# A change to a kernel

A Trainium2 kernel in Tile. Each change is traced through the code before it is run; then its result is given, and at the end why.

## The reference

~~~python
import numpy as np
import jax
import jax.numpy as jnp
def _softmax(x, axis=-1):
    return jax.nn.softmax(x, axis=axis)
def _gelu(x):
    return jax.nn.gelu(x, approximate=True)
def _silu(x):
    return jax.nn.silu(x)
def _sigmoid(x):
    return jax.nn.sigmoid(x)
def _layernorm(x, axis=-1, eps=1e-05):
    m = jnp.mean(x, axis=axis, keepdims=True)
    v = jnp.var(x, axis=axis, keepdims=True)
    return (x - m) / jnp.sqrt(v + eps)
def _scatter_add(tgt, idx, src, axis=0):
    return tgt.at[idx].add(src)
def _segment_sum(src, seg, n):
    return jax.ops.segment_sum(src, seg, n)
kernel_name = 'mk_prb_d1_jaxref_r4_eb16c9'
def setup_inputs(seed: int=0):
    np.random.seed(seed)
    _w = jnp.asarray
    def _L0_attn_setup():
        import jax, jax.numpy as jnp
        import numpy as np
        D_MODEL = 256
        STATE_DIM = 64
        BATCH = 4
        SEQ_LEN = 1024
        key = jax.random.key(seed)
        k_u, k_B, k_C = jax.random.split(key, 3)
        u = jax.random.normal(k_u, (BATCH, SEQ_LEN, D_MODEL), dtype=jnp.float32)
        log_lambda = jnp.linspace(2.94, 4.6, STATE_DIM, dtype=jnp.float32)
        B_w = jax.random.normal(k_B, (STATE_DIM, D_MODEL), dtype=jnp.float32) / np.sqrt(D_MODEL)
        C_w = jax.random.normal(k_C, (D_MODEL, STATE_DIM), dtype=jnp.float32) / np.sqrt(STATE_DIM)
        D = jnp.ones((D_MODEL,), dtype=jnp.float32)
        return {'u': u, 'log_lambda': log_lambda, 'B_w': B_w, 'C_w': C_w, 'D': D}
    _L0_attn_in = _L0_attn_setup()
    def _L0_ffn_setup():
        import jax, jax.numpy as jnp
        import numpy as np
        B, S, D, E, F = (4, 512, 256, 8, 1024)
        MIN_CAPACITY = 4
        def _make_waff():
            g = D // E
            scale = E / D
            w = np.zeros((E, D), np.float32)
            for i in range(E):
                w[i, i * g:(i + 1) * g] = scale
            return jnp.asarray(w)
        key = jax.random.key(seed)
        ks = jax.random.split(key, 6)
        inputs = jax.random.normal(ks[0], (B, S, D), dtype=jnp.float32)
        W1 = jax.random.normal(ks[1], (E, D, F), dtype=jnp.float32) * (1.0 / np.sqrt(D))
        b1 = jnp.zeros((E, F), dtype=jnp.float32)
        W2 = jax.random.normal(ks[2], (E, F, D), dtype=jnp.float32) * (1.0 / np.sqrt(F))
        b2 = jnp.zeros((E, D), dtype=jnp.float32)
        return {'inputs': inputs, 'waff': _make_waff(), 'W1': W1, 'b1': b1, 'W2': W2, 'b2': b2, 'affinity_threshold': jnp.float32(0.5)}
    _L0_ffn_in = _L0_ffn_setup()
    _d = {'L0_attn_u': _L0_attn_in['u'], 'L0_attn_log_lambda': _L0_attn_in['log_lambda'], 'L0_attn_B_w': _L0_attn_in['B_w'], 'L0_attn_C_w': _L0_attn_in['C_w'], 'L0_attn_D': _L0_attn_in['D'], 'L0_ffn_waff': _L0_ffn_in['waff'], 'L0_ffn_W1': _L0_ffn_in['W1'], 'L0_ffn_b1': _L0_ffn_in['b1'], 'L0_ffn_W2': _L0_ffn_in['W2'], 'L0_ffn_b2': _L0_ffn_in['b2'], 'L0_ffn_affinity_threshold': _L0_ffn_in['affinity_threshold']}
    _x0 = _d['L0_attn_u']
    _d['L0_attn_u'] = jax.random.normal(jax.random.fold_in(jax.random.key(seed), 1), (16, 512, 256), dtype=_x0.dtype)
    del _x0
    return _d
def reference(L0_attn_u, L0_attn_log_lambda, L0_attn_B_w, L0_attn_C_w, L0_attn_D, L0_ffn_waff, L0_ffn_W1, L0_ffn_b1, L0_ffn_W2, L0_ffn_b2, L0_ffn_affinity_threshold):
    def _L0_attn_ref(u, log_lambda, B_w, C_w, D):
        import jax, jax.numpy as jnp
        import numpy as np
        D_MODEL = 256
        STATE_DIM = 64
        BATCH = 4
        SEQ_LEN = 1024
        batch, seq_len, d = u.shape
        Bu = jnp.einsum('bld,nd->bln', u, B_w)
        lam = jax.nn.sigmoid(log_lambda)
        t = jnp.arange(seq_len, dtype=lam.dtype)
        kernel = lam[None, :] ** t[:, None]
        fft_len = 1
        while fft_len < 2 * seq_len:
            fft_len *= 2
        K_hat = jnp.fft.rfft(kernel, n=fft_len, axis=0)
        Bu_hat = jnp.fft.rfft(Bu, n=fft_len, axis=1)
        h_hat = K_hat[None, :, :] * Bu_hat
        h = jnp.fft.irfft(h_hat, n=fft_len, axis=1)[:, :seq_len, :]
        y = jnp.einsum('bln,dn->bld', h, C_w) + D * u
        return y
    def _L0_ffn_ref(inputs, waff, W1, b1, W2, b2, affinity_threshold):
        import jax, jax.numpy as jnp
        import numpy as np
        B, S, D, E, F = (4, 512, 256, 8, 1024)
        MIN_CAPACITY = 4
        def _make_waff():
            g = D // E
            scale = E / D
            w = np.zeros((E, D), np.float32)
            for i in range(E):
                w[i, i * g:(i + 1) * g] = scale
            return jnp.asarray(w)
        num = jnp.einsum('bsd,ed->bse', inputs, waff)
        x_norm = jnp.linalg.norm(inputs, axis=-1, keepdims=True)
        w_norm = jnp.linalg.norm(waff, axis=-1)
        aff = num / (x_norm * w_norm[None, None, :] + 1e-09)
        router_probs = jax.nn.softmax(aff, axis=-1)
        cap = jnp.floor(S * jax.nn.sigmoid(aff.mean() - affinity_threshold)).astype(jnp.int32)
        cap = jnp.minimum(jnp.maximum(cap, MIN_CAPACITY), S)
        tcr = jax.nn.one_hot(jnp.argmax(router_probs, axis=-1), E, dtype=inputs.dtype)
        order = jnp.argsort(-aff, axis=1)
        ranks = jnp.argsort(order, axis=1)
        ecr = (ranks < cap).astype(inputs.dtype)
        dispatch = tcr * ecr
        masks = jnp.moveaxis(dispatch, -1, 0)
        def body(acc, expert):
            W1e, b1e, W2e, b2e, me = expert
            xi = inputs * me[..., None]
            h = jax.nn.gelu(xi @ W1e + b1e, approximate=False)
            return (acc + (h @ W2e + b2e), None)
        out, _ = jax.lax.scan(body, jnp.zeros_like(inputs), (W1, b1, W2, b2, masks))
        return out
    x = L0_attn_u
    xn = _layernorm(x, axis=-1)
    x = x + _L0_attn_ref(xn, L0_attn_log_lambda, L0_attn_B_w, L0_attn_C_w, L0_attn_D) + _L0_ffn_ref(xn, L0_ffn_waff, L0_ffn_W1, L0_ffn_b1, L0_ffn_W2, L0_ffn_b2, L0_ffn_affinity_threshold)
    return x
_drawn_inputs = setup_inputs
def setup_inputs(seed=0):
    import zlib
    import numpy as np
    out = dict(_drawn_inputs(seed))
    spreads = {'L0_attn_D': (1.0, 0.2), 'L0_ffn_b1': (0.0, 0.302), 'L0_ffn_b2': (0.0, 0.1)}
    factors = {}
    for name, (base, spread) in spreads.items():
        noise = np.random.default_rng([zlib.crc32(name.encode()), seed]).standard_normal(out[name].shape)
        drawn = base * np.exp(spread * noise) if base else spread * noise
        out[name] = jnp.asarray(drawn.astype(out[name].dtype))
    for name, factor in factors.items():
        out[name] = (out[name] * factor).astype(out[name].dtype)
    return out
~~~

## The kernel

This version passes the check below. Parts that the changes do not touch are left out, as marked.

~~~python
from contextlib import ExitStack
import concourse.bass as bass
import concourse.tile as tile
from concourse import mybir
from concourse._compat import with_exitstack
from concourse.masks import make_identity
F32 = mybir.dt.float32
BF16 = mybir.dt.bfloat16
I32 = mybir.dt.int32
AF = mybir.ActivationFunctionType
ALU = mybir.AluOpType
AX = mybir.AxisListType
P = 128
B, S, D = 16, 512, 256
NS = 64
NE = 8
NF = 1024
NC = S // P
NT = B * NC
NTOK = B * S
ND = D // P
NFC = NF // P
HB = B // 2
HT = NT // 2
HTOK = NTOK // 2
PAIR = 2 * P
NP1 = 9
NP2 = (NTOK - NP1 * PAIR) // PAIR
NSING = NE
NG2 = NP2 + NSING
NHI1 = 2 * NP1
NHI2 = 2 * NP2 + NSING
WROW = ND * NF + NFC * D + NFC
NST = 4
ROW = NST + D
FAR = 16384.0
BIG = 8192.0
LN_EPS = 1e-5
AFF_EPS = 1e-9
MIN_CAPACITY = 4.0
CH = 8
# ... lines 42 to 57 left out
):
    nc = tc.nc
    PSUM = bass.MemoryType.PSUM
    dram = ctx.enter_context(tc.tile_pool(name="dram", bufs=1, space=bass.MemoryType.DRAM))
    row_d = dram.tile([NTOK, ROW], F32, name="row_d")
    z_d = dram.tile([NE, D], F32, name="z_d")
    x_rows = x.rearrange("b s d -> (b s) d")
    const = ctx.enter_context(tc.tile_pool(name="const", bufs=1))
    wpool = ctx.enter_context(tc.tile_pool(name="wpool", bufs=3))
    xsp = ctx.enter_context(tc.tile_pool(name="xs", bufs=3))
    hid = ctx.enter_context(tc.tile_pool(name="hid", bufs=2))
    held = ctx.enter_context(tc.tile_pool(name="held", bufs=NP1))
    ps_x = ctx.enter_context(tc.tile_pool(name="ps_x", bufs=1, space=PSUM))
    ps_h = ctx.enter_context(tc.tile_pool(name="ps_h", bufs=2, space=PSUM))
    ps_o = ctx.enter_context(tc.tile_pool(name="ps_o", bufs=1, space=PSUM))
    front_pools = ExitStack()
    fcon = front_pools.enter_context(tc.tile_pool(name="fcon", bufs=1))
    ident = const.tile([P, P], F32, name="ident")
    make_identity(nc, ident)
    ones = const.tile([P, P], F32, name="ones")
    nc.gpsimd.memset(ones, 1.0)
    wcat = fcon.tile([P, ND, NS + NE], F32, name="wcat")
    cw_sb = fcon.tile([P, D], F32, name="cw_sb")
    d_sb = const.tile([P, D], F32, name="d_sb")
    lam = const.tile([P, 1], F32, name="lam")
    thr_sb = const.tile([P, 1], F32, name="thr_sb")
    b1_sb = const.tile([P, NE, NFC], F32, name="b1_sb")
    b2_sb = const.tile([NE, D], F32, name="b2_sb")
# ... lines 86 to 94 left out
    def iota(pattern, name, mult=0, base=0, dt=F32):
        t = const.tile([P] + [n for _, n in pattern], dt, name=name)
        nc.gpsimd.iota(t, pattern, base=base, channel_multiplier=mult, allow_small_or_imprecise_dtypes=True)
        return t
# ... lines 99 to 101 left out
    ones_s = const.tile([P, S], F32, name="ones_s")
    nc.vector.memset(ones_s, 1.0)
    lam_all = fcon.tile([P, S], F32, name="lam_all")
    nc.vector.tensor_scalar(lam_all, ones_s, lam, None, ALU.mult)
    wide = fcon.tile([P, 2, ND, P], F32, name="wide")
    nc.vector.memset(wide, 0.0)
    wmean = fcon.tile([P, NS + NE], F32, name="wmean")
    wn = const.tile([P, NE], F32, name="wn")
    with tc.tile_pool(name="ps_w", bufs=1, space=PSUM) as ps_w:
        pw = ps_w.tile([P, 2, NS + NE], F32, name="pw")
        for dc in range(ND):
            nc.tensor.matmul(out=pw[:, 0, :], lhsT=ones, rhs=wcat[:, dc, :], start=(dc == 0), stop=(dc == ND - 1))
        nc.vector.tensor_scalar(wmean, pw[:, 0, :], -1.0 / D, None, ALU.mult)
        for dc in range(ND):
            nc.vector.tensor_add(wide[:, 0, dc, 0 : NS + NE], wcat[:, dc, :], wmean)
            nc.vector.tensor_add(wide[:, 1, dc, NS : 2 * NS], wcat[:, dc, :NS], wmean[:, :NS])
            nc.vector.tensor_add(wide[:, 1, dc, 0:NE], wcat[:, dc, NS:], wmean[:, NS:])
        wsq = fcon.tile([P, ND, NE], F32, name="wsq")
# ... lines 120 to 122 left out
        wss = const.tile([P, NE], F32, name="wss")
        nc.vector.tensor_copy(wss, pw[:, 1, :NE])
        wr = const.tile([P, NE], F32, name="wr")
        nc.scalar.activation(wn, wss, AF.Sqrt)
        nc.vector.tensor_scalar_max(wr, wn, 1e-30)
        nc.vector.reciprocal(wr, wr)
        nc.vector.tensor_mul(wr, wr, wss)
        nc.vector.tensor_add(wn, wn, wr)
        nc.vector.tensor_scalar_mul(wn, wn, 0.25 * D**0.5)
# ... lines 132 to 135 left out
    ones_b = const.tile([P, P], BF16, name="ones_b")
    nc.vector.tensor_copy(ones_b, ones)
    tri = const.tile([P, P], BF16, name="tri")
# ... lines 139 to 141 left out
    vals = const.tile([P, 2, HT, 2], BF16, name="vals")
# ... lines 143 to 145 left out
    v_f = const.tile([P, 1], F32, name="v_f")
# ... lines 147 to 150 left out
    for hf in range(2):
        nc.vector.tensor_copy(vals5[:, hf, :, :, 0], u_i.unsqueeze(2).to_broadcast([P, NC, HB]))
        nc.vector.tensor_scalar(vals5[:, hf, :, :, 1], v_t[:, hf, :, :], v_f, None, ALU.add)
    mvr = const.tile([P, B, NC, NST], F32, name="mvr")
    nc.gpsimd.memset(mvr, 0.0)
    numr = const.tile([P, S], F32, name="numr")
    aff = const.tile([P, 2, NC, HB, NE], F32, name="aff")
    disp = const.tile([P, 2, HT, NE], BF16, name="disp")
    rank = const.tile([P, 2, NE, HT], F32, name="rank")
    lo1 = const.tile([P, NT, P], BF16, name="lo1")
    pt1 = const.tile([P, HT, 2, NHI1], BF16, name="pt1")
    lo = const.tile([P, 2, HT], F32, name="lo")
    n1 = const.tile([P, NE], F32, name="n1")
    p1 = const.tile([P, NE], F32, name="p1")
    inv1 = const.tile([P, NHI1], I32, name="inv1")
    inv1n = const.tile([P, NHI1], I32, name="inv1n")
    inv_g = const.tile([P, NHI2], I32, name="inv_g")
    inv_s = const.tile([P, NHI2], I32, name="inv_s")
    gei1 = const.tile([P, NP1], I32, name="gei1")
    gei2 = const.tile([P, NG2], I32, name="gei2")
    mslot1 = const.tile([P, NHI1], F32, name="mslot1")
    mslot2 = const.tile([P, NHI2], F32, name="mslot2")
    call = const.tile([P, D], F32, name="call")
    NQ = B // 2
    xts, x4s, burs, hTs, halfs, prss = {}, {}, {}, {}, {}, {}
    def load(q, xt2=None, x4=None):
        xt2 = xt2 or fin.tile([P, 2, ND, S], F32, name="xt2", bufs=2)
        nc.sync.dma_start(out=xt2, in_=xt[q].rearrange("p (h dc s) -> p h dc s", h=2, dc=ND))
        xts[q] = xt2
        for h in range(2):
            t = x4[h] if x4 else fin.tile([P, NC, D], F32, name="x4", bufs=4)
            nc.sync.dma_start(out=t, in_=x[2 * q + h].rearrange("(p c) d -> p c d", p=P))
            x4s[q, h] = t
    def project(q):
        bur = burs[q] = held.tile([P, S], F32, name="bur", tag="y")
        for h in range(2):
            pb = ps_f.tile([P, S], F32, name="pb", tag="f")
            m = P if h else NS + NE
            for dc in range(ND):
                nc.tensor.matmul(
# ... lines 191 to 198 left out
            npart = fin.tile([P, S], F32, name="npart", bufs=2)
            nc.scalar.copy(npart[nrow : nrow + NE, :], pb[nrow : nrow + NE, :])
            k = 2 * q + h
            queue = nc.gpsimd if q < NQ // 2 else nc.scalar
            queue.dma_start(out=numr[k * NE : (k + 1) * NE, :], in_=npart[nrow : nrow + NE, :])
            nc.scalar.copy(bur[rows, :], pb[rows, :])
    def moments(q):
        for h in range(2):
            st = fin.tile([P, NC, 6], F32, name="st", bufs=2)
            for c in range(NC):
                nc.vector.bn_stats(out=st[:, c, :], in_=x4s[q, h][:, c, :])
            for c in range(NC):
                nc.vector.bn_aggr(out=mvr[:, 2 * q + h, c, 0:2], in_=st[:, c, :])
    def roots(q):
        r2 = fin.tile([P, 2, NC], F32, name="r2", bufs=2)
        r0 = fin.tile([P, 2, NC], F32, name="r0", bufs=2)
        nc.vector.tensor_scalar(
            r2, mvr[:, 2 * q : 2 * q + 2, :, 1], 0.25, 0.25 * LN_EPS, ALU.mult, ALU.add
        )
        nc.scalar.activation(r0, r2, AF.Sqrt)
        halfs[q] = r0, r2
    def inverses(q):
        r0, r2 = halfs[q]
        rs = mvr[:, 2 * q : 2 * q + 2, :, 2]
        r1 = fin.tile([P, 2, NC], F32, name="r1", bufs=2)
        nc.vector.reciprocal(r1, r0)
        nc.vector.tensor_mul(r1, r1, r2)
        nc.vector.tensor_add(r1, r1, r0)
        nc.vector.reciprocal(rs, r1)
    def scaled(q):
        prs = ps_f.tile([P, NC, P], F32, name="prs", tag="f")
        for c in range(NC):
            for h in range(2):
                nc.tensor.matmul(
                    out=prs[h * NS : (h + 1) * NS, c, :],
                    lhsT=mvr[:, 2 * q + h, c, 2:3].to_broadcast([P, NS]),
                    rhs=ident,
                    start=True,
                    stop=True,
                )
        prss[q] = prs
    def recur(q):
        bur = burs[q].rearrange("n (p c) -> n c p", c=NC)
        nc.vector.tensor_mul(bur, bur, prss[q])
        hT = hTs[q] = fin.tile([P, S], F32, name="hT", bufs=2)
        nc.vector.tensor_tensor_scan(
            out=hT, data0=lam_all, data1=burs[q], initial=0.0, op0=ALU.mult, op1=ALU.add
        )
    def outputs(q):
        hTc = hTs[q].rearrange("n (p c) -> n c p", c=NC)
        rows_out = []
        for h in range(2):
            yr = fin.tile([P, NC, ROW], F32, name="yrow", bufs=4)
            nc.scalar.copy(yr[:, :, 0:NST], mvr[:, 2 * q + h, :, :])
            rows_out.append(yr)
        for c2 in range(NC // 2):
            py = [ps_y.tile([P, 2, D], F32, name=f"py{h}") for h in range(2)]
            for k in range(2):
                c = 2 * c2 + k
                for h in range(2):
                    rows = slice(h * NS, (h + 1) * NS)
                    nc.tensor.matmul(
                        out=py[h][:, k, :], lhsT=hTc[rows, c, :], rhs=cw_sb[rows, :], start=True, stop=True
                    )
            for h in range(2):
                nc.scalar.copy(rows_out[h][:, 2 * c2 : 2 * c2 + 2, NST:], py[h])
        for h in range(2):
            b = 2 * q + h
            nc.scalar.dma_start(
                out=row_d[b * S : (b + 1) * S, :].rearrange("(p c) d -> p c d", p=P), in_=rows_out[h]
            )
    def urgent():
        return tc.high_priority()
    def small(pool, name, n=NE):
        return pool.tile([P, n], F32, name=name)
    def shifted(pool, name, v, add, bits):
        i = pool.tile([P, NE], I32, name=f"{name}_i")
        r = small(pool, name)
        nc.vector.tensor_scalar(i, v, float(add), None, ALU.add)
        nc.vector.tensor_single_scalar(i, i, bits, ALU.logical_shift_right)
        nc.vector.tensor_copy(r, i)
        return r
    def summed(pool, name, v):
        r = small(pool, name)
        nc.vector.tensor_tensor_scan(
            out=r, data0=ones_s[:, :NE], data1=v, initial=0.0, op0=ALU.mult, op1=ALU.add
        )
        return r
    def ranks(hf, rt, banks, tags, meanwhile=(None, None, None)):
        shape = [P, NC, HB]
        full = [P, HT, NE]
        def stat(k):
            return mvr[:, hf * HB : (hf + 1) * HB, :, k].rearrange("p b c -> p c b")
        q = rt.tile(shape, F32, name="q")
        nc.vector.tensor_mul(q, stat(1), stat(2))
        nc.vector.tensor_mul(q, q, stat(2))
        xr = rt.tile(shape, F32, name="xr")
        xi = rt.tile(shape, F32, name="xi")
# ... lines 297 to 303 left out
        den = rt.tile(full, F32, name="den", tag="den")
# ... lines 305 to 318 left out
        pn = banks[0].tile([P, NC, HB * NE], F32, name="pn", tag=tags[0])
# ... lines 320 to 328 left out
        best = rt.tile([P, HT], F32, name="best")
        bneg = rt.tile(full, F32, name="bneg", tag="bneg")
# ... lines 331 to 337 left out
        pr = banks[1].tile([P, 2, NE, HT], F32, name="pp", tag=tags[1])
# ... lines 339 to 343 left out
        run = rt.tile([P, NE, HT], F32, name="run")
# ... lines 345 to 352 left out
        ex = rt.tile([P, NE, HT], F32, name="ex")
# ... lines 354 to 359 left out
    def settle(hf, pr, ex, base):
        nc.vector.tensor_add(rank[:, hf], ex, pr[:, 0])
        nc.vector.tensor_tensor(
            rank[:, hf], rank[:, hf], base.unsqueeze(2).to_broadcast([P, NE, HT]), ALU.subtract
        )
    def experts_of(rt, tag, g_e, ge_i, ends):
        for g0, n, end in ends:
            ge = rt.tile([P, n, NE], F32, name=f"ge{tag}{g0}")
            nc.vector.tensor_tensor(
                ge,
                end.unsqueeze(1).to_broadcast([P, n, NE]),
                iota_g[:, :n].unsqueeze(2).to_broadcast([P, n, NE]),
                ALU.is_le,
            )
            nc.vector.tensor_reduce(g_e[:, g0 : g0 + n], ge, AX.X, ALU.add)
        nc.vector.tensor_scalar_min(ge_i, g_e, float(NE - 1))
    def halves(rt, tag, slot, n):
        s_i = rt.tile([P, n], I32, name=f"s_i{tag}")
        hi = rt.tile([P, n], F32, name=f"hi{tag}")
        nc.vector.tensor_copy(s_i, slot)
        nc.vector.tensor_single_scalar(s_i, s_i, 7, ALU.logical_shift_right)
        nc.vector.tensor_copy(hi, s_i)
        return hi
    def low_rows(hf, t0):
        nc.vector.tensor_tensor(
            lo1[:, hf * HT + t0 : hf * HT + t0 + CH, :],
            iota_lo.unsqueeze(1).to_broadcast([P, CH, P]),
            lo[:, hf, t0 : t0 + CH].unsqueeze(2).to_broadcast([P, CH, P]),
            ALU.is_equal,
        )
    def first_routing(rt, meanwhile):
# ... lines 391 to 395 left out
        before = small(rt, "before")
        nc.vector.tensor_sub(before, a_end, avail)
        nc.vector.tensor_scalar(room, before, -1.0, float(NP1), ALU.mult, ALU.add)
        nc.vector.scalar_tensor_tensor(out=p1, in0=room, scalar=0.0, in1=avail, op0=ALU.max, op1=ALU.min)
        g_e = small(rt, "g_e1", NP1)
        experts_of(rt, "a", g_e, gei1, ((0, NP1, a_end),))
        lim = small(rt, "lim1")
        nc.vector.tensor_scalar_mul(lim, p1, float(PAIR))
# ... lines 404 to 407 left out
        slot = rt.tile(shape, F32, name="slot1")
        far = rt.tile(shape, F32, name="far1")
# ... lines 410 to 413 left out
        pos = rt.tile([P, HT], F32, name="pos1")
# ... lines 415 to 419 left out
        eq = rt.tile([P, HT, NHI1], BF16, name="eq1")
# ... lines 421 to 430 left out
        pv = ps_o.tile([P, 2, NHI1], F32, name="pv1", tag="po")
# ... lines 432 to 447 left out
    def second_routing(rt, pt2, ps):
# ... lines 449 to 481 left out
        g_e = small(rt, "g_e2", NG2)
        experts_of(rt, "b", g_e, gei2, ((0, NP2, p_end), (NP2, NSING, s_end)))
        pos = rt.tile([P, 2, HT], F32, name="pos2")
        for hf in range(2):
            shape = [P, NE, HT]
            def over(v):
                return v.unsqueeze(2).to_broadcast(shape)
            slot = rt.tile(shape, F32, name="slot2", tag="den")
            far = rt.tile(shape, F32, name="far2", tag="bneg")
# ... lines 491 to 504 left out
        pv = ps.tile([P, 2, NHI2], F32, name="pv2", tag="m")
        for t0 in range(0, NT, CH):
            ts = slice(t0, t0 + CH)
            eq = rt.tile([P, CH, NHI2], BF16, name="eq2", tag="mp", bufs=2)
# ... lines 509 to 536 left out
    def bias_shares(zp):
        gb = zp.tile([P, NE * (NFC * NE + 1)], F32, name="gb")
        nc.vector.memset(gb, 0.0)
        nc.scalar.activation(
            gb.rearrange("p (e k) -> p e k", e=NE)[:, :, : NFC * NE].rearrange("p e (c m) -> p e c m", m=NE)[:, :, :, 0],
            b1_sb,
            AF.Gelu,
        )
        fold = zp.tile([P, NE], F32, name="fold")
        nc.vector.tensor_add(fold, ident[:, 0:NE], ident[:, 32 : 32 + NE])
        nc.vector.tensor_add(fold, fold, ident[:, 64 : 64 + NE])
        crow = zp.tile([P, D], F32, name="crow")
        nc.vector.memset(crow, 0.0)
        pz = ps_f.tile([P, 2, D], F32, name="pz", tag="f")
        w2 = {}
        def load_w2(i):
            e, c = divmod(4 * i, NFC)
            w2[i] = zp.tile([P, 4, D], F32, name="w2s", bufs=2)
            k = ND * NF + c * D
            nc.sync.dma_start(
                out=w2[i], in_=w[e * P : (e + 1) * P, k : k + 4 * D].rearrange("p (c d) -> p c d", c=4)
            )
        def products(i):
            for c in range(4):
                m = 4 * i + c
                j = m % 3
                e = m // NFC
                nc.tensor.matmul(
                    out=pz[32 * j : 32 * j + NE, 0, :],
                    lhsT=gb[:, m * NE + 0 : (m + 1) * NE],
                    rhs=w2[i][:, c, :],
                    start=(m < 3),
                    stop=(m >= NE * NFC - 3),
                )
        def shares():
            for j in range(3):
                nc.scalar.copy(crow[32 * j : 32 * j + NE, :], pz[32 * j : 32 * j + NE, 0, :])
            pca = ps_f.tile([P, 2, D], F32, name="pca", tag="f")
            nc.tensor.matmul(out=pca[:, 0, :], lhsT=ones, rhs=crow, start=True, stop=False)
            nc.tensor.matmul(out=pca[:, 0, :], lhsT=ones[:NE, :], rhs=b2_sb, start=False, stop=True)
            nc.tensor.matmul(out=pca[:NE, 1, :], lhsT=fold, rhs=crow, start=True, stop=True)
            nc.scalar.copy(call, pca[:, 0, :])
            z8 = zp.tile([NE, D], F32, name="z8")
            nc.scalar.copy(z8, pca[:NE, 1, :])
            nc.scalar.dma_start(out=z_d, in_=z8)
        return load_w2, products, shares
    def gather(t, src, idx):
        nc.gpsimd.indirect_dma_start(
            out=t, out_offset=None, in_=src, in_offset=bass.IndirectOffsetOnAxis(ap=idx, axis=0)
        )
    def expert(g, gei):
        return nc.sync.value_load(gei[0:1, g : g + 1], min_val=0, max_val=NE - 1)
    def weights(e):
        ws = wpool.tile([P, WROW], F32, name="ws", tag="ws")
        nc.sync.dma_start(out=ws, in_=w[bass.ds(e * P, P), :])
        return ws
    def bias_row(e):
        zb = fp.tile([P, D], F32, name="zb", bufs=3)
        nc.sync.dma_start(out=zb, in_=z_d[bass.ds(e, 1), :].to_broadcast([P, D]))
        return zb
    def turned(xn, n, px_pool):
        px = px_pool.tile([P, ND, PAIR], F32, name="px", tag="px")
        for dc in range(ND):
            for s in range(n):
                nc.tensor.transpose(px[:, dc, s * P : (s + 1) * P], xn[:, s, dc * P : (dc + 1) * P], ident)
        xsT = hid.tile([P, ND, PAIR], F32, name="xsT")
        nc.vector.tensor_copy(xsT[:, :, : n * P], px[:, :, : n * P])
        return xsT
    def hidden(ws, xsT, n, po_pool, between):
        nt = n * P
        w1s = ws[:, : ND * NF]
        w2s = ws[:, ND * NF : ND * NF + NFC * D]
        b1s = ws[:, ND * NF + NFC * D :]
        hs = hid.tile([P, NFC, PAIR], F32, name="hs", tag="hs")
        for c2 in range(NFC // 2):
            ph = ps_h.tile([P, 2, PAIR], F32, name="ph", tag="ph")
            for k in range(2):
                c = 2 * c2 + k
                for dc in range(ND):
                    nc.tensor.matmul(
                        out=ph[:, k, :nt],
                        lhsT=w1s[:, dc * NF + c * P : dc * NF + (c + 1) * P],
                        rhs=xsT[:, dc, :nt],
                        start=(dc == 0),
                        stop=(dc == ND - 1),
                    )
            for k in range(2):
                c = 2 * c2 + k
                nc.scalar.activation(hs[:, c, :nt], ph[:, k, :nt], AF.Gelu, bias=b1s[:, c : c + 1])
            between(c2)
        po = po_pool.tile([P, 2, D], F32, name="po", tag="po")
        for s in range(n):
            for c in range(NFC):
                nc.tensor.matmul(
                    out=po[:, s, :],
                    lhsT=hs[:, c, s * P : (s + 1) * P],
                    rhs=w2s[:, c * D : (c + 1) * D],
                    start=(c == 0),
                    stop=(c == NFC - 1),
                )
        return po
    def rows_of(src_x, src_row, inv, k0, n, stats_only=False):
        if stats_only:
            xs = xsp.tile([P, 2, D], F32, name="xs")
            yr = xsp.tile([P, 2, NST], F32, name="st")
        else:
            xs = fp.tile([P, 2, D], F32, name="sums", bufs=7)
            yr = fp.tile([P, 2, ROW], F32, name="yr", bufs=4)
        for s in range(n):
            gather(xs[:, s, :], src_x, inv[:, k0 + s : k0 + s + 1])
        for s in range(n):
            if stats_only:
                gather(
                    yr[:, s, :],
                    src_row.rearrange("t (k n) -> (t k) n", n=NST),
                    inv1n[:, k0 + s : k0 + s + 1],
                )
            else:
                gather(yr[:, s, :], src_row, inv[:, k0 + s : k0 + s + 1])
        return xs, yr
    def normal(xs, st, n):
        xn = xsp.tile([P, 2, D], F32, name="xn", bufs=2)
        for s in range(n):
            nc.vector.tensor_scalar(
                xn[:, s, :], xs[:, s, :], st[:, s, 0:1], st[:, s, 2:3], ALU.subtract, ALU.mult
            )
        return xn
    def rests(xs, yr, xn, n):
        v = fp.tile([P, 2, D], F32, name="v", tag="v")
        def over(t):
            return t.unsqueeze(1).to_broadcast([P, n, D])
        r = xs[:, :n, :]
        nc.vector.tensor_add(r, r, yr[:, :n, NST:])
        nc.vector.tensor_tensor(v[:, :n, :], xn[:, :n, :], over(d_sb), ALU.mult)
        nc.vector.tensor_add(r, r, v[:, :n, :])
        nc.vector.tensor_tensor(r, r, over(call), ALU.add)
    def finish(zb, y, r, inv, mslot, k0, n):
        v = fp.tile([P, 2, D], F32, name="w", tag="v")
        nc.vector.tensor_tensor(
            v[:, :n, :], y[:, :n, :], zb.unsqueeze(1).to_broadcast([P, n, D]), ALU.subtract
        )
        for s in range(n):
            nc.vector.scalar_tensor_tensor(
                out=r[:, s, :], in0=v[:, s, :], scalar=mslot[:, k0 + s : k0 + s + 1], in1=r[:, s, :],
                op0=ALU.mult, op1=ALU.add,
            )
            put = nc.gpsimd.indirect_dma_start(
                out=out,
                out_offset=bass.IndirectOffsetOnAxis(ap=inv[:, k0 + s : k0 + s + 1], axis=0),
                in_=r[:, s, :],
                in_offset=None,
                bounds_check=NTOK - 1,
                oob_is_err=False,
            )
            tc.declare_no_dep(put.ins, group="rows", reason="a token has one slot, and so one writer")
            tc.add_to_no_dep_group("rows", put.ins)
    def capacity(mk, ps):
        cap = small(mk, "cap", 1)
        col = small(mk, "col", 1)
        nc.vector.tensor_reduce(col, aff.rearrange("p h c b e -> p (h c b e)"), AX.X, ALU.add)
        pm = ps.tile([P, 1], F32, name="pm", tag="m")
        with urgent():
            nc.tensor.matmul(out=pm, lhsT=ones, rhs=col, start=True, stop=True)
        nc.vector.tensor_scalar(cap, pm, 1.0 / (NT * P * NE), thr_sb, ALU.mult, ALU.subtract)
        nc.scalar.activation(cap, cap, AF.Exp, scale=-1.0)
        nc.vector.tensor_scalar_add(cap, cap, 1.0)
        nc.vector.reciprocal(cap, cap)
        nc.vector.tensor_scalar_mul(cap, cap, float(S))
        cap_i = mk.tile([P, 1], I32, name="cap_i")
        nc.vector.tensor_copy(cap_i, cap)
        cap_r = small(mk, "cap_r", 1)
        nc.vector.tensor_copy(cap_r, cap_i)
        above = small(mk, "above", 1)
        nc.vector.tensor_tensor(above, cap_r, cap, ALU.is_gt)
        nc.vector.tensor_sub(cap, cap_r, above)
        nc.vector.tensor_scalar(cap, cap, MIN_CAPACITY, float(S), ALU.max, ALU.min)
        return cap
    def capacity_mask(mk, pt2, ps):
        cap = capacity(mk, ps)
        pa = ps.tile([P, S], F32, name="pa", tag="m")
        with urgent():
            for c in range(NC):
                nc.tensor.transpose(pa[:, c * P : (c + 1) * P], affc[:, c, :], ident)
        row = mk.tile([P, S], F32, name="row")
        nc.vector.tensor_copy(row.rearrange("k (p c) -> k c p", c=NC), pa.rearrange("k (c p) -> k c p", c=NC))
        junk = mk.tile([P, S], F32, name="junk")
        cnt = mk.tile([P, 1], F32, name="cnt")
        plus = mk.tile([P, 1], F32, name="plus")
        sgn = mk.tile([P, 1], F32, name="sgn")
        kth = mk.tile([P, 1], F32, name="kth")
        tmp1 = mk.tile([P, 1], F32, name="tmp1")
        nc.vector.tensor_scalar(junk, row, 0.0, None, ALU.is_ge, ALU.add, accum_out=cnt)
        nc.vector.tensor_tensor(plus, cnt, cap, ALU.is_ge)
        nc.vector.tensor_scalar(sgn, plus, 2.0, -1.0, ALU.mult, ALU.add)
        nc.vector.tensor_scalar(tmp1, cap, 2.0, -float(S + 1), ALU.mult, ALU.add)
        nc.vector.tensor_mul(tmp1, tmp1, plus)
        nc.vector.tensor_sub(kth, tmp1, cap)
        nc.vector.tensor_scalar_add(kth, kth, float(S + 1))
        srow = mk.tile([P, S], F32, name="srow", tag="srow")
        nc.vector.tensor_scalar(srow, row, sgn, None, ALU.mult)
        found = mk.tile([P, 1], I32, name="found")
        cand = mk.tile([P, 1], I32, name="cand")
        take = mk.tile([P, 1], I32, name="take")
        nc.vector.memset(found, 0)
        for bit in range(30, -1, -1):
            nc.vector.tensor_single_scalar(cand, found, 1 << bit, ALU.bitwise_or)
            nc.vector.tensor_scalar(
                junk, srow, cand.bitcast(F32), None, ALU.is_ge, ALU.add, accum_out=cnt
            )
            nc.vector.tensor_tensor(take, cnt, kth, ALU.is_ge)
            nc.vector.copy_predicated(found, take, cand)
        least = mk.tile([P, 1], F32, name="least")
        nc.vector.tensor_mul(least, found.bitcast(F32), sgn)
        sel = mk.tile([P, S], F32, name="sel")
        nc.vector.tensor_scalar(sel, row, least, None, ALU.is_gt, ALU.add, accum_out=cnt)
        nc.vector.tensor_sub(tmp1, cap, cnt)
        tie = mk.tile([P, S], F32, name="tie", tag="affc")
        nc.vector.tensor_scalar(tie, row, least, None, ALU.is_equal)
        nc.vector.tensor_tensor_scan(
            out=junk, data0=ones_s, data1=tie, initial=0.0, op0=ALU.mult, op1=ALU.add
        )
        nc.vector.scalar_tensor_tensor(
            out=junk, in0=junk, scalar=tmp1, in1=tie, op0=ALU.is_le, op1=ALU.mult
        )
        nc.vector.tensor_add(sel, sel, junk)
        ps_s = ps.tile([P, S], F32, name="ps_s", tag="m")
        selc = sel.rearrange("k (p c) -> k c p", c=NC)
        with urgent():
            for c in range(NC):
                nc.tensor.transpose(ps_s[:, c * P : (c + 1) * P], selc[:, c, :], ident)
        own = mk.tile([P, 2, NC, HB * NE], F32, name="own", tag="srow")
        nc.vector.tensor_tensor(
            own,
            disp.rearrange("p h (c b) e -> p h c (b e)", c=NC),
            ps_s.rearrange("p (c h k) -> p h c k", c=NC, h=2),
            ALU.mult,
        )
        mtok = mk.tile([P, NT], F32, name="mtok")
        nc.vector.tensor_reduce(mtok, own.rearrange("p h c (b e) -> p (h c b) e", e=NE), AX.X, ALU.add)
        for tag, pt, nt, nhi, mslot in (("1", pt1, HT, NHI1, mslot1), ("2", pt2, NT, NHI2, mslot2)):
            pk = ps.tile([P, nhi], F32, name=f"pk{tag}", tag="m")
            for t0 in range(0, nt, CH):
                ts = slice(t0, t0 + CH)
                mp = mk.tile([P, CH, nhi], BF16, name="mp", tag="mp", bufs=2)
                nc.vector.tensor_tensor(
                    mp, pt[:, ts, 1, :], mtok[:, ts].unsqueeze(2).to_broadcast([P, CH, nhi]), ALU.mult
                )
                with urgent():
                    for t in range(t0, t0 + CH):
                        nc.tensor.matmul(
                            out=pk, lhsT=lo1[:, t, :], rhs=mp[:, t - t0, :], start=(t == 0), stop=(t == nt - 1)
                        )
            nc.vector.tensor_single_scalar(mslot, pk, 0.0, ALU.is_gt)
    PE, DVE, ACT, POOL, SP = (e.engine for e in (nc.tensor, nc.vector, nc.scalar, nc.gpsimd, nc.sync))
    wss = {}
    rows = {}
    def fetch1(g):
        wss[g] = weights(expert(g, gei1))
    def gather1(g):
        if g < NP1:
            rows[g] = rows_of(x_rows, row_d[:HTOK, :], inv1, 2 * g, 2, stats_only=True)
    HQ = NQ // 2
    with front_pools:
        fin = front_pools.enter_context(tc.tile_pool(name="fin", bufs=2))
        rt1 = front_pools.enter_context(tc.tile_pool(name="rt1", bufs=1))
        ps_f = front_pools.enter_context(tc.tile_pool(name="ps_f", bufs=2, space=PSUM))
        ps_y = front_pools.enter_context(tc.tile_pool(name="ps_y", bufs=1, space=PSUM))
        with tc.manual_schedule(engines={PE, DVE, ACT, POOL, SP}):
            for q in range(HQ + 2):
                load(q)
            x_late = wpool.tile([P, WROW], F32, name="x_late", tag="ws")
            late = [
                dict(
                    xt2=hid.tile([P, 2, ND, S], F32, name="xt_late", tag="hs"),
                    x4=[
                        x_late[:, k * NC * D : (k + 1) * NC * D].rearrange("p (c d) -> p c d", c=NC)
                        for k in (2 * j, 2 * j + 1)
                    ],
                )
                for j in range(2)
            ]
            load(HQ + 2, **late[0])
            for q in range(HQ):
                project(q)
                moments(q)
                roots(q)
                if q > 0:
                    scaled(q - 1)
                    recur(q - 1)
                inverses(q)
                if q > 1:
                    outputs(q - 2)
            def meanwhile_roots():
                scaled(HQ - 1)
            def meanwhile_products():
                outputs(HQ - 2)
                project(HQ)
            def meanwhile_ranks():
                recur(HQ - 1)
                outputs(HQ - 1)
                project(HQ + 1)
            routed = first_routing(rt1, (meanwhile_roots, meanwhile_products, meanwhile_ranks)).ins
            fetch1(0)
            load(HQ + 3, **late[1])
            fetch1(1)
            gather1(0)
            gather1(1)
            gather1(2)
        with tc.issue_after(routed):
            for q in range(HQ, NQ):
                if q > HQ + 1:
                    project(q)
                moments(q)
                roots(q)
                inverses(q)
                scaled(q)
                recur(q)
                outputs(q)
    with (
        tc.tile_pool(name="fp", bufs=2) as fp,
        tc.tile_pool(name="pt", bufs=1) as ptp,
        tc.tile_pool(name="mk", bufs=1) as mk,
        tc.tile_pool(name="ps_f2", bufs=1, space=PSUM) as ps_f,
        tc.tile_pool(name="ps_x2", bufs=1, space=PSUM) as ps_x2,
        tc.tile_pool(name="ps_o2", bufs=1, space=PSUM) as ps_o2,
        tc.tile_pool(name="ps_m", bufs=1, space=PSUM) as ps_m,
    ):
        pt2 = ptp.tile([P, NT, 2, NHI2], BF16, name="pt2")
        second_routing(mk, pt2, ps_m)
        affc = mk.tile([P, NC, P], F32, name="affc", tag="affc")
        nc.vector.tensor_copy(
            affc.rearrange("p c (h k) -> p h c k", h=2), aff.rearrange("p h c b e -> p h c (b e)")
        )
        capacity_mask(mk, pt2, ps_m)
        load_w2, products, shares = bias_shares(mk)
        order = list(range(NP1))
        for g in range(NP2):
            order.append(NP1 + g)
            if g % 3 == 1:
                order.append(NP1 + NP2 + g // 3)
        steps = NP1 + NG2
        assert len(order) == steps
        xns, xsTs, zbs = {}, {}, {}
        def span(i):
            g = order[i] - NP1
            return (2 * i, 2) if g < 0 else (2 * g, 2) if g < NP2 else (NP2 + g, 1)
        def gathered(i):
            if i < NP1:
                gather1(i)
            elif i < steps:
                rows[i] = rows_of(x_rows, row_d, inv_g, *span(i))
        def summed_up(i):
            if i < steps:
                n = span(i)[1]
                with urgent():
                    xns[i] = normal(*rows[i], n)
                if i >= NP1:
                    rests(*rows[i], xns[i], n)
        def turn(i):
            if i < steps:
                with urgent():
                    xsTs[i] = turned(xns[i], span(i)[1], (ps_x, ps_x2)[i % 2])
        def fetched(i):
            if i < NP1:
                fetch1(i)
            elif i < steps:
                e = expert(order[i] - NP1, gei2)
                wss[i] = weights(e)
                zbs[i] = bias_row(e)
        AHEAD = 4
        FIRST = 3
        pieces = list(range(NE * NFC // 4))
        held_y = {}
        waiting = None
        done = 0
        with tc.manual_schedule(engines={PE, DVE, POOL, SP}):
            summed_up(0)
            turn(0)
            summed_up(1)
            for i in range(steps):
                fetched(i + 2)
                if i >= NP1:
                    zbs[i] = bias_row(expert(order[i] - NP1, gei2))
                if i > NP1:
                    finish(zbs[i - 1], po, rows[i - 1][0], inv_s, mslot2, *span(i - 1))
                if i + 3 < NP1:
                    gathered(i + 3)
                elif i + 3 == NP1:
                    for k in range(AHEAD):
                        gathered(NP1 + k)
                elif i >= NP1:
                    gathered(i + AHEAD)
                now = [pieces.pop(0) for _ in range(4) if pieces] if FIRST <= i < NP1 else []
                for k in now:
                    load_w2(k)
                def between(c2):
                    if c2 == NFC // 4:
                        turn(i + 1)
                    if c2 < len(now):
                        products(now[c2])
                po = hidden(wss[i], xsTs[i], span(i)[1], (ps_o, ps_o2)[i % 2], between)
                if now and not pieces:
                    shares()
                if i < NP1:
                    held_y[i] = held.tile([P, 2, D], F32, name="y", tag="y")
                    nc.scalar.copy(held_y[i], po)
                summed_up(i + 2)
                if waiting is not None:
                    zb, rows1 = waiting
                    rests(*rows1, normal(*rows1, 2), 2)
                    finish(zb, held_y[done], rows1[0], inv1, mslot1, 2 * done, 2)
                    done += 1
                    waiting = None
                elif i > NP1 and (i - NP1) % 3 == 1 and done < NP1:
                    waiting = (bias_row(expert(done, gei1)), rows_of(x_rows, row_d, inv1, 2 * done, 2))
            finish(zbs[steps - 1], po, rows[steps - 1][0], inv_s, mslot2, *span(steps - 1))
        assert done == NP1 and waiting is None and not pieces
def kernel(**inputs):
    import concourse.bacc as _bacc
    import numpy as _np
    from concourse.bass_utils import run_bass_kernel_spmd as _run
    def flat(name):
        return _np.asarray(inputs[name])
    w1 = flat("L0_ffn_W1").reshape(NE, ND, P, NF).transpose(0, 2, 1, 3).reshape(NE * P, ND * NF)
    w2 = flat("L0_ffn_W2").reshape(NE, NFC, P, D).transpose(0, 2, 1, 3).reshape(NE * P, NFC * D)
    b1 = flat("L0_ffn_b1").reshape(NE, NFC, P)
    u = flat("L0_attn_u")
    given = {
        "x": u,
        "xt": u.reshape(B // 2, 2, S, ND, P).transpose(0, 4, 1, 3, 2).reshape(B // 2, P, 2 * ND * S),
        "log_lambda": flat("L0_attn_log_lambda"),
        "bwT": flat("L0_attn_B_w").T,
        "cwT": flat("L0_attn_C_w").T,
        "dskip": flat("L0_attn_D"),
        "waffT": flat("L0_ffn_waff").T,
        "w": _np.concatenate([w1, w2, b1.transpose(0, 2, 1).reshape(NE * P, NFC)], axis=1),
        "b1": b1.transpose(2, 0, 1).reshape(P, NE * NFC),
        "b2": flat("L0_ffn_b2"),
        "thr": flat("L0_ffn_affinity_threshold").reshape(1),
    }
    nc = _bacc.Bacc("TRN2", target_bir_lowering=False, num_devices=1)
    arrays, args = {}, []
    for name, a in given.items():
        a = _np.ascontiguousarray(a)
        arrays[f"in_{name}_dram"] = a
        args.append(
            nc.dram_tensor(f"in_{name}_dram", a.shape, mybir.dt.from_np(a.dtype), kind="ExternalInput").ap()
        )
    out = nc.dram_tensor("out_0_dram", (NTOK, D), F32, kind="ExternalOutput").ap()
    with tile.TileContext(nc) as tc:
        ssm_moe_kernel(tc, *args, out)
    r = _run(nc, [arrays], core_ids=[0])
    return r.results[0]["out_0_dram"].reshape(B, S, D)
~~~

## The check

Each version is built for the chip and then run in the instruction-level simulator with its race detector on. The run must end, and the outputs must be finite and agree with the reference within bounds. A version can fail by a data race, a semaphore race, a deadlock, NaN or inf, wrong values, a read of memory that it has not written, or a refusal by the build. The simulator fills memory that was never written with NaN and refuses most reads of bytes that still belong to an earlier tile. Tile gives a tile its slot at its first write; tiles of one tag take their slots in the order in which the code first writes them, while other ready work may be reordered; a deadlock over slots is found when the kernel is built.

## Change 1, to the kernel above

~~~diff
--- before.py
+++ after.py
@@ -854,8 +854,8 @@
                 outputs(q)
     with (
         tc.tile_pool(name="fp", bufs=2) as fp,
-        tc.tile_pool(name="pt", bufs=1) as ptp,
-        tc.tile_pool(name="mk", bufs=1) as mk,
+        tc.tile_pool(name="pt", bufs=1, reuse_waits="tile") as ptp,
+        tc.tile_pool(name="mk", bufs=1, reuse_waits="tile") as mk,
         tc.tile_pool(name="ps_f2", bufs=1, space=PSUM) as ps_f,
         tc.tile_pool(name="ps_x2", bufs=1, space=PSUM) as ps_x2,
         tc.tile_pool(name="ps_o2", bufs=1, space=PSUM) as ps_o2,
@@ -904,12 +904,13 @@
                 wss[i] = weights(e)
                 zbs[i] = bias_row(e)
         AHEAD = 4
-        FIRST = 3
-        pieces = list(range(NE * NFC // 4))
+        pieces = NE * NFC // 4
         held_y = {}
         waiting = None
         done = 0
         with tc.manual_schedule(engines={PE, DVE, POOL, SP}):
+            load_w2(0)
+            load_w2(1)
             summed_up(0)
             turn(0)
             summed_up(1)
@@ -926,16 +927,16 @@
                         gathered(NP1 + k)
                 elif i >= NP1:
                     gathered(i + AHEAD)
-                now = [pieces.pop(0) for _ in range(4) if pieces] if FIRST <= i < NP1 else []
-                for k in now:
-                    load_w2(k)
-                def between(c2):
-                    if c2 == NFC // 4:
+                def between(c2, i=i):
+                    k = 2 * i + c2 - 2
+                    if c2 == 1:
                         turn(i + 1)
-                    if c2 < len(now):
-                        products(now[c2])
+                    elif c2 > 1 and k < pieces:
+                        products(k)
+                        if k + 2 < pieces:
+                            load_w2(k + 2)
                 po = hidden(wss[i], xsTs[i], span(i)[1], (ps_o, ps_o2)[i % 2], between)
-                if now and not pieces:
+                if 2 * i + 2 == pieces:
                     shares()
                 if i < NP1:
                     held_y[i] = held.tile([P, 2, D], F32, name="y", tag="y")
@@ -950,7 +951,7 @@
                 elif i > NP1 and (i - NP1) % 3 == 1 and done < NP1:
                     waiting = (bias_row(expert(done, gei1)), rows_of(x_rows, row_d, inv1, 2 * done, 2))
             finish(zbs[steps - 1], po, rows[steps - 1][0], inv_s, mslot2, *span(steps - 1))
-        assert done == NP1 and waiting is None and not pieces
+        assert done == NP1 and waiting is None
 def kernel(**inputs):
     import concourse.bacc as _bacc
     import numpy as _np
~~~

### Trace

1. The hunks, in order.
- Hunk 1: pools `pt` and `mk` gain `reuse_waits="tile"`. It touches every `mk` tile (`gb`, `crow`, `w2s`, `z8`, the mask tiles and others) and `pt2`.
- Hunk 2: `FIRST` is removed, `pieces` becomes the integer 16, and `load_w2(0)`, `load_w2(1)` move to the head of the manual block. It touches tag `w2s` (2 slots) and the SP queue.
- Hunk 3: `between` is rewritten: `turn(i + 1)` moves from `c2 == 2` to `c2 == 1`; `products(k)` runs at `c2` 2 and 3 with `k = 2 * i + c2 - 2`, followed by `load_w2(k + 2)`; `shares()` moves from `i == 6` to `2 * i + 2 == 16`. It touches `pz`, `pca` (tag `f` of `ps_f2`, 1 slot), `px`, `xsT`, `call`, `z_d`.
- Hunk 4: the assert loses `not pieces`.

2. Index coverage. `NE * NFC // 4` = 64 / 4 = 16, and `hidden` calls `between(c2)` for `c2` = 0..3.
- i = 0: c2 = 2 gives k = 0, load 2; c2 = 3 gives k = 1, load 3.
- i = 3: k = 6, 7; loads 8, 9.
- i = 6: k = 12, 13; loads 14, 15.
- i = 7: k = 14, 15; `k + 2 < pieces` is false, no loads.
- i = 8: k = 16, 17 fail `k < pieces`.
Products 0..15 each run once, ascending. `w2[k]` is created by the preloads for k = 0, 1 and at `products(k - 2)` otherwise, so each key exists before use.

3. The accumulation in `pz`. m runs 0..63 ascending, `start=(m < 3)` opens three groups at partitions 0, 32 and 64, each 8 wide, columns 0..255. Does spreading it over steps 0..7 instead of 3..6 let another start clear its bits? The Trainium skill (PSUM — Partial Sum Buffer) states that a first matmul clears the bits of its own bank on the quadrants it writes. The three groups lie in quadrants 0, 1, 2. The interleaved `ph`, `px`, `po` writes go to other live tiles, hence other banks. PSUM count: `ps_x` 1, `ps_h` 2, `ps_o` 1, four second-phase pools 1 each, 8 banks, each tile 2 KiB or less. `stop=(m >= 61)` ends each group once.

4. Slots of `w2s`, `bufs=2`. Load k + 2 takes the slot of load k, released by `products(k)`, written on the line before it. On SP, which instructions now stand behind a blocked load, and does PE need them earlier? Step i order on SP: `fetched(i + 2)`, then loads 2i + 2 and 2i + 3. Behind them is `fetched(i + 3)`, read by PE only in step i + 3. `products(2i)` needs load 2i, issued in step i − 1 behind `fetched(i + 1)`, whose `ws` slot (3 slots) is freed by `hidden(i - 2)`, earlier on PE. No cycle among these.

5. Slot of `pz`. First write is now `products(0)` in step 0, which reads `gb`. `gb` comes from a DVE memset and an ACT Gelu written in `bias_shares`, before the manual block. `pz` is the first tile of tag `f` in `ps_f2`; its bank waits at most on front-phase PSUM tiles, whose readers are written before the second `with` block. Does PE now stall on DVE work that needs later PE work? The memset of `gb` is written after `capacity_mask`, whose PE instructions lie outside the manual block and are marked `urgent()`. `normal` in `summed_up(0)` is also DVE and written after the same mask code, and step 0 needs it already; `gb` also waits for front-phase tiles on its bytes, whose PE work is written before the manual block, so it likely closes no cycle. The mask matmuls use `ps_m`, not tag `f`. Lines of `second_routing` are left out.

6. The two preloads on SP. Their slots are `mk` bytes, freed when the front pools' tiles are released. Behind them come `fetched(2)` and the rest. Front work for q = 4..7 needs SP only for `load(q)`, all written in the first manual block. `fetch1(1)` and `load(HQ + 3)` precede the preloads in code order. `fetched(2)` itself waits for a free slot of tag `ws`, likely that of `x_late`, released after `moments(7)`, so SP was likely already tied to the front phase at this point. The order closes without a cycle.

7. `shares()` at i = 7. `2 * 7 + 2 == 16`; it follows `hidden(7)`, inside which products 14 and 15 ran, so `pz` is complete. `pca` takes the single `f` slot after the three ACT copies into `crow` release `pz`. Who first reads `z_d` and `call`?
- `bias_row` runs in `fetched(i + 2)` and reads `z_d`. At i = 7, `fetched(9)` is called at the top of the loop: 9 is not below `NP1` = 9, so the branch `elif i < steps` runs. The printed `fetched` holds `zbs[i] = bias_row(e)` in that branch, and the diff context confirms the line.
- So at i = 7 `nc.sync.dma_start(out=zb, in_=z_d[bass.ds(e, 1), :]...)` is written before `shares()` of the same trip writes `z_d`. Before the change `now` was filled at i = 3, 4, 5, 6 and `shares()` ran at i = 6, one trip ahead of `fetched(9)`. After it, the first access to `z_d` in code order is a read.

8. Is that read ordered after the write anyway? The dependency follows code order: the read comes first, so `nc.scalar.dma_start(out=z_d, in_=z8)` is the later access and waits for the read. No other printed line writes `z_d`; it is declared by `dram.tile([NE, D], F32, name="z_d")`. The DMA therefore reads a row of 1 KiB that nothing has written, on every schedule.

9. Does the value reach the output? At i = 9, `zbs[i] = bias_row(expert(order[i] - NP1, gei2))` overwrites `zbs[9]` with a fresh load after `shares()`, and `finish(zbs[i - 1], ...)` at i = 10 uses that one. The tile loaded at i = 7 has no reader, so NaN does not reach `out`. The fault is the read itself; `fetched(10)` at i = 8 already follows the write.

10. `call`: first reader is `rests` in `summed_up(9)`, written at i = 7 after `shares()`. That order holds.

11. `turn(i + 1)` at `c2 == 1`. It reads `xns[i + 1]`, made by `summed_up` in the previous trip (or before the loop for i = 0). `xsT` has 2 slots: tile i + 1 takes the slot of i − 1, whose last matmul ran in `hidden(i - 1)`. `px` alternates pools and was released by the copy of turn i − 1.

12. `reuse_waits="tile"`. No printed line defines this argument, and the verdict does not rest on it. `pieces` is a plain integer, so the shortened assert holds with `done` logic untouched.

13. Weighing. The one fault shown by printed lines is the read of `z_d` in `fetched(9)` at i = 7, ahead of its only writer, certain on every schedule. Its result is discarded, which leaves a chance that the run tolerates it and passes; a build refusal of a read-before-write tile is a lesser possibility. The forecast is a read of memory never written.

Verdict before the run: it reads memory that it has not written, or goes out of bounds (chance of passing: 30 in 100).

### Result

The version produced NaN or inf.

~~~text
NonfiniteError: z_d_58 has 32768 nan elements, 100%
~~~

## Trying a fix

Step 7 found this fault: `fetched(9)` at i = 7 reads `z_d` before `shares()` writes it. The 32768 elements are the [128, 256] broadcast in `bias_row`. A repair must drop that early read; the load at i = 9 already supplies the tile that `finish` uses.

~~~diff
--- before.py
+++ after.py
@@ -903,5 +903,4 @@
                 e = expert(order[i] - NP1, gei2)
                 wss[i] = weights(e)
-                zbs[i] = bias_row(e)
         AHEAD = 4
         pieces = NE * NFC // 4
~~~

The first read of `z_d` becomes the load at i = 9, written after `shares()` at i = 7. Every i from 9 on still sets `zbs[i]`. Tag `zb` has 3 slots: at most `zbs[i - 1]`, `zbs[i]` and the tile in `waiting` are live, and each next load finds a slot freed by an earlier `finish`. A second fault from `reuse_waits` or the respread products may remain, but the failing version was already built. Chance of passing: 88 in 100.

The patched version passed the check.

The run confirms that the read in `fetched(9)` was the fault and that no second one shows; nothing ran on a chip. The patch cures it and gives up no part of the change, since every tile so loaded was replaced before `finish` read it. "A repair must drop that early read" is too strong: calling `fetched(i + 2)` after `shares()` in the trip would also put the write first in code order.

## Why change 1 failed

The deciding rule is the simulator's, and it comes from the message: a DMA source that holds NaN stops the run even if nothing uses the result. That the read finds the NaN fill follows from code order.

The same line of `fetched` stands in the passing kernel, where `shares()` at i = 6 protected it.

By the code only the checker objects, since no instruction reads the tile loaded at i = 7; not run on a chip.

The trace in hindsight. Step 7 decided it, and step 8, which found no other writer, holds too.

The result settles the doubts of steps 8 and 13. The build accepted the kernel, and the simulator did not tolerate the discarded read. It reported the unwritten bytes as NaN in `z_d`, so the failure came as NaN or inf rather than as the read of unwritten memory that the verdict named. The message says nothing of `out`, so step 9 rests on the code.

Step 5 rested partly on left-out lines of `second_routing`, and step 12 left `reuse_waits="tile"` open. The patched version keeps that argument on `pt` and `mk`, the preloads and the new `between`, so the check finds no fault there. The trace named no second fault.

To carry over. When a change moves the first write of a tile to a later place in the code, such as a later loop trip, compute the trip of every look-ahead read such as `fetched(i + 2)` and its place within the trip. Include loads whose result is later replaced and never used.
